# A change to a kernel

A Trainium2 kernel in Tile for eight cores. Each change is traced through the code before it is run; then its result is given, and at the end why.

## The inputs

From the reference program:

~~~python
kernel_name = 'mk_early_fusion_d1_tok_img1024_r4_20f143'
~~~

The reference program's inputs, by name, type and shape, before any split over the cores:

~~~text
x: bfloat16 [16, 256, 64, 2]
txt: bfloat16 [16, 128, 256]
L0_tok_log_dt: bfloat16 [256]
L0_tok_inv_A_real: bfloat16 [256, 64]
L0_tok_A_imag: bfloat16 [256, 64]
L0_tok_B_ri: bfloat16 [256, 64, 2]
L0_attn_rby: bfloat16 [3]
L0_attn_Wq: bfloat16 [256, 256]
L0_attn_bq: bfloat16 [256]
L0_attn_Wk: bfloat16 [256, 256]
L0_attn_bk: bfloat16 [256]
L0_attn_Wv: bfloat16 [256, 256]
L0_attn_bv: bfloat16 [256]
L0_attn_Wo: bfloat16 [256, 256]
L0_attn_bo: bfloat16 [256]
L0_attn_ln_gamma: bfloat16 [256]
L0_attn_ln_beta: bfloat16 [256]
L0_ffn_shared_up: bfloat16 [2, 128, 256]
L0_ffn_shared_down: bfloat16 [2, 256, 128]
L0_ffn_routed_up: bfloat16 [16, 128, 256]
L0_ffn_routed_down: bfloat16 [16, 256, 128]
L0_ffn_router_w: bfloat16 [16, 256]
~~~

## The kernel

This version passes the check below.

~~~python
import math
from contextlib import nullcontext
import numpy as np
import concourse.bass as bass
import concourse.tile as tile
from concourse import mybir
from concourse.masks import make_identity
F32 = mybir.dt.float32
BF = mybir.dt.bfloat16
ACT = mybir.ActivationFunctionType
ALU = mybir.AluOpType
AX = mybir.AxisListType
ALL = ("core_a", "core_b", "hbm")
GROUPS = [list(range(8))]
S = 384
def input_shard_spec():
    return {
        "x": (None, ALL, None, None),
        "txt": (ALL, None, None),
        "L0_tok_log_dt": (ALL,),
        "L0_tok_inv_A_real": (ALL, None),
        "L0_tok_A_imag": (ALL, None),
        "L0_tok_B_ri": (ALL, None, None),
    }
def _pos_table():
    pos = np.zeros((128, 3), np.float64)
    p = np.arange(128)
    pos[:, 0] = 2 * p
    pos[:, 1] = 2 * p + 1
    pos[:, 2] = 256 + p
    i_even = np.arange(0, 256, 2, dtype=np.float64)
    den = np.power(10000.0, 2.0 * i_even / 256)
    t = pos[:, :, None] / den[None, None, :] / (2 * math.pi)
    return t.astype(np.float32)
MROW = np.zeros((128, 4), np.float32)
MROW[:, 0] = np.where(np.arange(128) % 32 >= 16, 0.0, -3e38)
MROW[:, 1] = np.where(np.arange(128) % 32 >= 16, -3.3, 1.65)
MROW[:, 2] = np.where(np.arange(128) % 32 == 16, 0.0, 1.0)
MROW[:, 3] = np.where(np.arange(128) % 32 == 16, -1.0, 0.0)
def kernel(tc, ins, outs):
    nc = tc.nc
    out = outs[0]
    with (
        tc.sbuf_pool(name="const", bufs=1) as cp,
        tc.sbuf_pool(name="small", bufs=6) as sp,
        tc.psum_pool(name="ps", bufs=2) as pp,
    ):
        with tc.sbuf_pool(name="early", bufs=1) as ep:
            st = _early(tc, nc, ins, cp, ep, pp)
        with tc.sbuf_pool(name="work", bufs=2, reuse_waits="tile") as wp:
            _late(tc, nc, out, cp, sp, wp, pp, st)
def _early(tc, nc, ins, cp, ep, pp):
    V, A, G, T = nc.vector, nc.scalar, nc.gpsimd, nc.tensor
    def ps2(dtype=F32):
        if dtype == F32:
            return pp.tile([128, 2, 512], F32, tag="s", name="pss")
        return pp.tile([128, 2, 1024], BF, tag="s", name="psz")
    def psc(dtype=F32):
        if dtype == F32:
            return pp.tile([128, 512], F32, tag="c", name="psc")
        return pp.tile([128, 1024], BF, tag="c", name="psd")
    def ps(dtype=F32):
        if dtype == F32:
            return pp.tile([128, 512], F32, tag="a", name="psa")
        return pp.tile([128, 1024], BF, tag="a", name="psb")
    idb = cp.tile([128, 128], BF, name="idb")
    make_identity(nc, idb[:])
    prm = ep.tile([16, 2, 128], BF, name="prm")
    nc.sync.dma_start(out=prm[:, 0, :], in_=ins["L0_tok_inv_A_real"][:, :].rearrange("(g h) n -> g (h n)", h=2))
    ldt = ep.tile([16, 2], BF, name="ldt")
    nc.sync.dma_start(out=ldt[:], in_=ins["L0_tok_log_dt"][:].rearrange("(g h) -> g h", h=2))
    nc.sync.dma_start(out=prm[:, 1, :], in_=ins["L0_tok_A_imag"][:, :].rearrange("(g h) n -> g (h n)", h=2))
    bri = ep.tile([16, 128, 2], BF, name="bri")
    nc.sync.dma_start(out=bri[:], in_=ins["L0_tok_B_ri"][:, :, :].rearrange("(g h) n r -> g (h n) r", h=2))
    rby = cp.tile([128, 3], BF, name="rby")
    nc.sync.dma_start(out=rby[:], in_=ins["L0_attn_rby"][:].partition_broadcast(128))
    ctn = ep.tile([128, 4, 128], BF, name="ctn")
    nc.sync.dma_start(out=ctn[:], in_=ins["x"][:, :, :, :].rearrange("c (m f) n r -> (c m) f (n r)", f=4))
    t0 = ep.tile([128, 3, 128], F32, name="t0")
    post = nc.inline_tensor(_pos_table(), name="postab")
    nc.sync.dma_start(out=t0[:], in_=post[:, :, :])
    wrm = cp.tile([1, 2], F32, name="wrm")
    V.memset(wrm[:], 0.0)
    A.activation(wrm[:], wrm[:], ACT.Exp)
    wn = {}
    for nm in ("Wq", "Wk", "Wv", "Wo"):
        w = ep.tile([128, 2, 256], BF, name="n" + nm)
        nc.sync.dma_start(out=w[:], in_=ins["L0_attn_" + nm][:, :].rearrange("(o p) i -> p o i", p=128))
        wn[nm] = w
    bqn = ep.tile([8, 32], BF, name="bqn")
    nc.sync.dma_start(out=bqn[:], in_=ins["L0_attn_bq"][:].rearrange("(o d) -> o d", o=8))
    msk = cp.tile([128, 4], F32, name="msk")
    mskd = nc.inline_tensor(MROW, name="mskd")
    nc.sync.dma_start(out=msk[:], in_=mskd[:, :])
    txt = cp.tile([128, 2, 256], BF, name="txt")
    nc.sync.dma_start(out=txt[:], in_=ins["txt"][:, :, :].rearrange("b p d -> p b d"))
    bc = {}
    for nm in ("bv", "bo", "ln_gamma", "ln_beta"):
        w = cp.tile([128, 256], BF, name="c" + nm)
        nc.sync.dma_start(out=w[:], in_=ins["L0_attn_" + nm][:].partition_broadcast(128))
        bc[nm] = w
    rwn = ep.tile([16, 256], BF, name="rwn")
    nc.sync.dma_start(out=rwn[:], in_=ins["L0_ffn_router_w"][:, :])
    wbuf = cp.tile([128, 9216], BF, name="wbuf")
    upn = wbuf[:, 0:4608].rearrange("p (e f) -> p e f", f=256)
    dnn = wbuf[:, 4608:9216].rearrange("p (e u f) -> p e u f", u=2, f=128)
    nc.sync.dma_start(out=upn[:, 0:2, :], in_=ins["L0_ffn_shared_up"][:, :, :].rearrange("r e h -> e r h"))
    nc.sync.dma_start(out=dnn[:, 0:2, :, :], in_=ins["L0_ffn_shared_down"][:, :, :].rearrange("r (p u) e -> p r u e", u=2))
    ruv = ins["L0_ffn_routed_up"][:, :, :].rearrange("r e h -> e r h")
    rdv = ins["L0_ffn_routed_down"][:, :, :].rearrange("r (p u) e -> p r u e", u=2)
    for q in range(4):
        nc.sync.dma_start(out=upn[:, 2 + 4 * q : 6 + 4 * q, :], in_=ruv[:, 4 * q : 4 * q + 4, :])
        nc.sync.dma_start(out=dnn[:, 2 + 4 * q : 6 + 4 * q, :, :], in_=rdv[:, 4 * q : 4 * q + 4, :, :])
    scl = cp.tile([128, 8], F32, name="scl")
    V.tensor_scalar(scl[:, 0:1], rby[:, 2:3], 0.1 * math.sin(2.0 * math.pi * 0.25), 1.0, ALU.mult, ALU.add)
    V.reciprocal(scl[:, 0:1], scl[:, 0:1])
    V.memset(scl[:, 6:7], 0.25)
    ang = ep.tile([128, 3, 256], F32, name="ang")
    pe = cp.tile([128, 3, 256], F32, name="pe")
    ldb = ep.tile([16, 2, 64], BF, name="ldb")
    V.tensor_copy(ldb[:], ldt[:].unsqueeze(2).to_broadcast([16, 2, 64]))
    pkp = ps2(BF)
    pin = [prm[:, 0, :], ldb[:].rearrange("g h n -> g (h n)"), prm[:, 1, :], bri[:, :, 0], bri[:, :, 1]]
    for i, ap in enumerate(pin):
        T.transpose(pkp[:, 0, 16 * i : 16 * i + 16], ap, idb[0:16, 0:16])
    pv = pkp[:, 0, 0:80].rearrange("p (a g) -> p a g", g=16)
    ex = ep.tile([128, 2, 16], F32, name="ex")
    A.activation(ex[:], pv[:, 0:2, :], ACT.Exp)
    B2 = ep.tile([128, 2, 16], F32, name="B2")
    b2i = A.mul(B2[:], pv[:, 3:5, :], 2.0)
    with tc.issue_after(b2i.ins):
        A.activation(ang[:, :, 0::2], t0[:], ACT.Identity, scale=scl[:, 0:1])
        A.activation(ang[:, :, 1::2], t0[:], ACT.Identity, scale=scl[:, 0:1], bias=scl[:, 6:7])
    BIG = 12582912.0
    G.tensor_scalar(pe[:], ang[:], BIG, BIG, ALU.add, ALU.subtract)
    G.tensor_sub(ang[:], ang[:], pe[:])
    P = ep.tile([128, 2, 17, 16], F32, name="P")
    U = ep.tile([128, 2, 16], F32, name="U")
    sq = ep.tile([128, 2, 16], F32, name="sq")
    V.scalar_tensor_tensor(U[:, 0, :], ex[:, 0, :], -0.5, ex[:, 1, :], ALU.mult, ALU.mult)
    V.scalar_tensor_tensor(U[:, 1, :], pv[:, 2, :], 0.5, ex[:, 1, :], ALU.mult, ALU.mult)
    V.tensor_mul(sq[:], U[:], U[:])
    V.tensor_add(sq[:, 0, :], sq[:, 0, :], sq[:, 1, :])
    V.scalar_tensor_tensor(sq[:, 1, :], U[:, 0, :], -2.0, sq[:, 0, :], ALU.mult, ALU.add)
    V.tensor_scalar(sq[:, 1, :], sq[:, 1, :], 1.0, None, ALU.add)
    V.tensor_scalar(sq[:, 0, :], sq[:, 0, :], -1.0, 1.0, ALU.mult, ALU.add)
    V.reciprocal(sq[:, 1, :], sq[:, 1, :])
    V.tensor_mul(P[:, 0, 1, :], sq[:, 0, :], sq[:, 1, :])
    V.scalar_tensor_tensor(P[:, 1, 1, :], U[:, 1, :], 2.0, sq[:, 1, :], ALU.mult, ALU.mult)
    ctp = ps2(BF)
    cv = ctp[:].rearrange("p a f -> p (a f)")[:, 0:512].rearrange("p (r u f) -> p r u f", r=2, u=2)
    for r in range(2):
        for u in range(2):
            for h in range(2):
                T.transpose(cv[64 * h : 64 * h + 64, r, u, :], ctn[:, u * 2 + h, r::2], idb[:])
    ct = ep.tile([128, 16, 2, 16], BF, name="ct")
    for r in range(2):
        A.mul(
            ct[:, :, r, :].rearrange("p (m u) c -> p u m c", u=2),
            cv[:, r].rearrange("p u (c m) -> p u m c", c=16),
            1.0 - 2.0 * r,
        )
    Yb = ep.tile([128, 16, 2, 2, 4, 16], BF, name="Yb")
    G1 = ep.tile([128, 4, 16], F32, name="G1")
    G2 = ep.tile([128, 4, 2, 16], F32, name="G2")
    def products(eng, a, t):
        if t == 0:
            in1 = G1[:, a, :].unsqueeze(2).unsqueeze(3).to_broadcast([128, 16, 2, 16])
        else:
            in1 = G2[:, a].rearrange("p r g -> p g r").unsqueeze(3).to_broadcast([128, 16, 2, 16])
        return eng.tensor_mul(Yb[:, :, t, :, a, :], ct[:], in1)
    G.tensor_copy(G1[:, 0, :], B2[:, 0, :])
    G.tensor_copy(G2[:, 0, 1, :], B2[:, 1, :])
    G.tensor_scalar(G2[:, 0, 0, :], B2[:, 1, :], -1.0, None, ALU.mult)
    products(G, 0, 0)
    products(G, 0, 1)
    Pb = ep.tile([128, 2, 64, 16], BF, name="Pb")
    V.memset(Pb[:, 0, 0:1, :], 1.0)
    V.memset(Pb[:, 1, 0:1, :], 0.0)
    m1 = ep.tile([128, 2, 16, 16], F32, name="m1")
    m2 = ep.tile([128, 2, 16, 16], F32, name="m2")
    def level(k):
        n = 1 << k
        src = P[:, :, 1 : n + 1, :]
        zr = P[:, 0:1, n : n + 1, :].to_broadcast([128, 2, n, 16])
        zi = P[:, 1:2, n : n + 1, :].to_broadcast([128, 2, n, 16])
        V.tensor_mul(m1[:, :, 0:n, :], src, zr)
        V.tensor_mul(m2[:, :, 0:n, :], src, zi)
        dst = (P if n < 16 else Pb)[:, :, n + 1 : 2 * n + 1, :]
        V.tensor_sub(dst[:, 0], m1[:, 0, 0:n, :], m2[:, 1, 0:n, :])
        V.tensor_add(dst[:, 1], m1[:, 1, 0:n, :], m2[:, 0, 0:n, :])
    for k in range(4):
        level(k)
    pbc = A.copy(Pb[:, :, 1:17, :], P[:, :, 1:17, :])
    pebo = cp.tile([128, 3, 256], F32, name="pebo")
    upT = cp.tile([128, 18, 2, 128], BF, name="upT")
    dnT = cp.tile([128, 18, 256], BF, name="dnT")
    def expert_weights(e0, eng=None):
        cpy = A.copy if eng is None else eng.tensor_copy
        for src, dst in ((upn, upT), (dnn, dnT)):
            p = psc(BF)
            for e in range(2):
                for i in range(2):
                    sv = src[:, e0 + e, i * 128 : i * 128 + 128] if src is upn else src[:, e0 + e, i, :]
                    T.transpose(p[:, (e * 2 + i) * 128 : (e * 2 + i + 1) * 128], sv, idb[:])
            if src is upn:
                r = cpy(dst[:, e0 : e0 + 2].rearrange("p e i f -> p (e i f)"), p[:, 0:512])
            else:
                r = cpy(
                    dst[:, e0 : e0 + 2].rearrange("p e (q u) -> p e u q", u=2),
                    p[:, 0:512].rearrange("p (e u q) -> p e u q", e=2, u=2),
                )
        return r
    with tc.issue_after(pbc.ins):
        for e0 in range(0, 12, 2):
            pbc = expert_weights(e0)
    ZZ = ep.tile([128, 4, 2, 16], F32, name="ZZ")
    zt = ep.tile([128, 2, 3, 2, 16], F32, name="zt")
    def zsq(o, z):
        q = zt[:, 0, 0]
        V.tensor_mul(q, z, z)
        V.scalar_tensor_tensor(o[:, 1, :], z[:, 0, :], 2.0, z[:, 1, :], ALU.mult, ALU.mult)
        V.tensor_sub(o[:, 0, :], q[:, 0, :], q[:, 1, :])
    def zmul(o, z, w, n):
        a, b_ = zt[:, 0, 0:n], zt[:, 1, 0:n]
        V.tensor_mul(a, z, w[:, 0:1, :].unsqueeze(1).to_broadcast([128, n, 2, 16]))
        V.tensor_mul(b_, z, w[:, 1:2, :].unsqueeze(1).to_broadcast([128, n, 2, 16]))
        V.tensor_sub(o[0], a[:, :, 0, :], b_[:, :, 1, :])
        V.tensor_add(o[1], a[:, :, 1, :], b_[:, :, 0, :])
    zsq(ZZ[:, 0], P[:, :, 16, :])
    zsq(ZZ[:, 1], ZZ[:, 0])
    zsq(ZZ[:, 2], ZZ[:, 1])
    zmul((ZZ[:, 3:4, 0, :], ZZ[:, 3:4, 1, :]), ZZ[:, 1:2], ZZ[:, 2], 1)
    zmul((G1[:, 1:4, :], G2[:, 1:4, 1, :]), ZZ[:, 1:4], B2[:], 3)
    V.tensor_scalar(G2[:, 1:4, 0, :], G2[:, 1:4, 1, :], -1.0, None, ALU.mult)
    z32 = ep.tile([128, 2, 16], BF, name="z32")
    V.tensor_copy(z32[:], ZZ[:, 0])
    level(4)
    b1 = ep.tile([128, 2, 31, 16], BF, name="b1")
    b2 = ep.tile([128, 2, 31, 16], BF, name="b2")
    V.tensor_mul(b1[:], Pb[:, :, 1:32, :], z32[:, 0:1, :].unsqueeze(2).to_broadcast([128, 2, 31, 16]))
    V.tensor_mul(b2[:], Pb[:, :, 1:32, :], z32[:, 1:2, :].unsqueeze(2).to_broadcast([128, 2, 31, 16]))
    V.tensor_sub(Pb[:, 0, 33:64], b1[:, 0], b2[:, 1])
    V.tensor_add(Pb[:, 1, 33:64], b1[:, 1], b2[:, 0])
    products(G, 1, 0)
    products(V, 2, 0)
    products(V, 3, 0)
    products(G, 1, 1)
    products(V, 2, 1)
    last = products(V, 3, 1)
    Ks = [ep.tile([128, 16, 64], BF, name="Ks%d" % h) for h in range(2)]
    kps = [[ps2()[:, 0, :], ps2()[:, 0, :]], [psc()[:], psc()[:]]]
    for t in range(2):
        for u in range(2):
            kv = [k.rearrange("p (g b) -> p g b", b=64) for k in kps[u]]
            for g in range(8):
                for q, (t_, r, w) in enumerate(((0, 0, 0), (0, 1, 1), (1, 1, 0), (1, 0, 1))):
                    if t_ != t:
                        continue
                    for h in range(2):
                        r0 = 64 * h
                        lmm = T.matmul(
                            kv[h][r0 : r0 + 64, g, :],
                            lhsT=Yb[r0 : r0 + 64, 8 * u + g, t, r].rearrange("p a c -> p (a c)"),
                            rhs=Pb[r0 : r0 + 64, w, :, 8 * u + g],
                            start=(q == 0 and g == 0),
                            stop=(q == 3),
                            skip_group_check=True,
                        )
            if t == 1:
                ksa = A.copy(Ks[0][0:64, 8 * u : 8 * u + 8], kv[0][0:64])
                ksv = V.tensor_copy(Ks[1][64:128, 8 * u : 8 * u + 8], kv[1][64:128])
    ksq = pbc
    with tc.issue_after(ksa.ins):
        sn = A.activation(pe[:], ang[:], ACT.Sin, scale=6.283185)
    with tc.issue_after(sn.ins):
        A.activation(wrm[:], wrm[:], ACT.Exp)
    with tc.issue_after(lmm.ins):
        for e0 in range(12, 18, 2):
            expert_weights(e0, V)
        p = ps2()
        for k in range(10):
            T.matmul(
                p[:, k % 2, :], lhsT=idb[:], rhs=upT[:, 0:2].rearrange("p e i f -> p (e i f)"), start=True, stop=True, skip_group_check=True
            )
    hk = cp.tile([128, 2, 2, 256], BF, name="hk")
    with tc.collective(replica_groups=GROUPS, shared_outs=[hk[:]], sems=1) as cc:
        tot = 0
        for c2 in range(2):
            for h in range(2):
                tot += cc.remote_dma_broadcast_einops(
                    hk[:, c2, h, :],
                    Ks[h][64 * h + c2 : 64 * h + 64 : 2].rearrange("p g b -> p (g b)"),
                    remote_sem=cc.sems[0],
                    rearrange="R (a S) (g b) -> S (R g) (a b)",
                    sizes={"a": 4, "g": 16, "b": 64},
                ) or 16
        cc.wait_inc(cc.sems[0], tot, acquire=[hk[:]])
    with tc.issue_after(last.ins):
        V.tensor_scalar(scl[:, 1:2], rby[:, 0:1], 0.1, 1.0, ALU.mult, ALU.add)
        V.tensor_scalar(scl[:, 4:5], rby[:, 1:2], 1e-6, 1e-5, ALU.mult, ALU.add)
        V.scalar_tensor_tensor(scl[:, 2:3], rby[:, 1:2], 0.05, scl[:, 1:2], ALU.mult, ALU.add)
        V.scalar_tensor_tensor(scl[:, 3:4], rby[:, 2:3], 0.05, scl[:, 1:2], ALU.mult, ALU.add)
        V.scalar_tensor_tensor(scl[:, 2:3], rby[:, 2:3], 0.15, scl[:, 2:3], ALU.mult, ALU.add)
        V.tensor_scalar(scl[:, 5:6], rby[:, 2:3], 0.1 * math.sin(2.0 * math.pi * 0.5), 1.0, ALU.mult, ALU.add)
        V.tensor_scalar(scl[:, 2:3], scl[:, 2:3], 0.25, None, ALU.mult)
    gam = cp.tile([128, 256], F32, name="gam")
    wT = {}
    for nm in ("Wk", "Wq"):
        w = cp.tile([128, 2, 16, 32], BF, name="t" + nm)
        if nm == "Wk":
            V.memset(w[:], 0.0)
        p = ps(BF)
        for o in range(2):
            for i in range(2):
                T.transpose(p[:, i * 256 + o * 128 : i * 256 + o * 128 + 128], wn[nm][:, o, i * 128 : i * 128 + 128], idb[:])
        for i in range(2):
            pv = p[:, i * 256 : i * 256 + 256].rearrange("p (h d) -> p h d", d=16)
            A.copy(w[:, i, :, 0:16], pv)
            if nm == "Wq":
                A.copy(w[:, i, :, 16:32], pv)
        wT[nm] = w
    for nm in ("Wv", "Wo"):
        w = cp.tile([128, 2, 256], BF, name="t" + nm)
        p = ps(BF)
        for o in range(2):
            for i in range(2):
                T.transpose(p[:, i * 256 + o * 128 : i * 256 + o * 128 + 128], wn[nm][:, o, i * 128 : i * 128 + 128], idb[:])
        A.copy(w[:].rearrange("p i o -> p (i o)"), p[:, 0:512])
        wT[nm] = w
    bq2 = ep.tile([8, 2, 2, 16], BF, name="bq2")
    G.tensor_copy(bq2[:], bqn[:].rearrange("o (h d) -> o h d", h=2).unsqueeze(2).to_broadcast([8, 2, 2, 16]))
    bcol = cp.tile([128, 4], F32, name="bcol")
    p = ps(BF)
    for u in range(2):
        T.transpose(p[64 * u : 64 * u + 64, 0:8], bq2[:].rearrange("o h r d -> o (h r d)"), idb[0:8, 0:8])
    for u in range(2):
        V.tensor_copy(bcol[64 * u : 64 * u + 64, :], p[64 * u : 64 * u + 64, u:8:2])
    onesb = cp.tile([128, 128], BF, name="onesb")
    V.memset(onesb[:], 1.0)
    hpw = cp.tile([128, 4], F32, name="hpw")
    G.memset(hpw[:, 0:3], -0.5)
    G.memset(hpw[:, 3:4], 0.5)
    wsq = ep.tile([128, 512], F32, name="wsq")
    wac = ep.tile([128, 1], F32, name="wac")
    wab = ep.tile([128, 1], BF, name="wab")
    cc1 = cp.tile([128, 1], F32, name="cc1")
    with tc.issue_after(ksq.ins):
        A.activation(wsq[:], wn["Wk"][:].rearrange("p o i -> p (o i)"), ACT.Square, accum_out=wac[:])
    V.tensor_scalar(wab[:], wac[:], 1.0 / 256.0, None, ALU.mult)
    p = ps()
    T.matmul(p[:, 0:1], lhsT=onesb[:], rhs=wab[:], start=True, stop=True)
    V.tensor_copy(cc1[:], p[:, 0:1])
    G.tensor_tensor(cc1[:], cc1[:], hpw[:, 3:4], ALU.pow)
    G.tensor_tensor(cc1[:], cc1[:], msk[:, 1:2], ALU.mult)
    rw = cp.tile([128, 2, 16], BF, name="rw")
    p = ps(BF)
    for i in range(2):
        T.transpose(p[:, 16 * i : 16 * i + 16], rwn[:, 128 * i : 128 * i + 128], idb[0:16, 0:16])
    V.tensor_copy(rw[:].rearrange("p i e -> p (i e)"), p[:, 0:32])
    return dict(
        txt=txt, hk=hk, pe=pe, pebo=pebo, bc=bc, scl=scl, gam=gam, wT=wT, bcol=bcol, cc1=cc1, rw=rw, upn=upn, dnn=dnn, wbuf=wbuf,
        idb=idb, onesb=onesb, hpw=hpw, msk=msk, ps=ps, ps2=ps2, psc=psc, upT=upT, dnT=dnT, ksv=ksv, last=last,
    )
class _Ordered:
    def __init__(self, tc, eng):
        self.tc, self.eng, self.on = tc, eng, False
    def _pin(self, ins):
        return self.tc.keep_in_program_order(ins) if self.on else ins
    def matmul(self, *a, **k):
        return self._pin(self.eng.matmul(*a, **k))
    def transpose(self, *a, **k):
        return self._pin(self.eng.transpose(*a, **k))
def _late(tc, nc, out, cp, sp, wp, pp, st_):
    V, A, G = nc.vector, nc.scalar, nc.gpsimd
    T = _Ordered(tc, nc.tensor)
    txt, hk, pe, pebo, bc, scl, gam, wT, bcol, cc1, rw, upn, dnn, wbuf, idb, onesb, hpw, msk, ps, ps2, psc, upT, dnT, ksv, last = (
        st_[k]
        for k in "txt hk pe pebo bc scl gam wT bcol cc1 rw upn dnn wbuf idb onesb hpw msk ps ps2 psc upT dnT ksv last".split()
    )
    QT = [cp.tile([128, 4, S], BF, name="QT%d" % b) for b in range(2)]
    KT = [cp.tile([128, 4, S], BF, name="KT%d" % b) for b in range(2)]
    Vp = [cp.tile([128, 3, 16, 17], BF, name="Vp%d" % b) for b in range(2)]
    xr = [cp.tile([128, 3, 256], F32, name="xr%d" % b) for b in range(2)]
    hb = [cp.tile([128, 3, 256], F32, name="hb%d" % b) for b in range(2)]
    h2 = [cp.tile([128, 3, 256], F32, name="h2%d" % b) for b in range(2)]
    xb1 = [cp.tile([128, 3, 256], BF, name="xb1%d" % b) for b in range(2)]
    xT2 = [cp.tile([128, 2, S], BF, name="xT2%d" % b) for b in range(2)]
    osb = [cp.tile([128, 3, 256], BF, name="osb%d" % b) for b in range(2)]
    gB = [cp.tile([128, 3, 16, 128], BF, name="gB%d" % b) for b in range(2)]
    gd = [nc.dram_tensor("gd%d" % b, [3, 16, 128], BF) for b in range(2)]
    sums = cp.tile([128, 2, 3, 16], F32, name="sums")
    for b in range(2):
        V.memset(Vp[b][:, :, :, 16:17], 1.0)
    def stats(src, eps, nm):
        st = sp.tile([128, 6], F32, name="st" + nm)
        mv = sp.tile([128, 2], F32, name="mv" + nm)
        rs = sp.tile([128, 1], F32, name="rs" + nm)
        V.bn_stats(st[:], src)
        V.bn_aggr(mv[:], st[:])
        G.tensor_scalar(rs[:], mv[:, 1:2], eps, None, ALU.add)
        pw = G.tensor_tensor(rs[:], rs[:], hpw[:, 0:1], ALU.pow)
        return mv, rs, pw
    xss = {}
    def ln1(jobs):
        n = len(jobs)
        srcs = [txt[:, b, :] if t == 2 else hk[:, b, t, :] for b, t in jobs]
        st = sp.tile([128, 2, 6], F32, name="st1")
        mv = sp.tile([128, 2, 2], F32, name="mv1")
        rs = sp.tile([128, 2], F32, name="rs1")
        nm = sp.tile([128, 2], F32, name="nm1")
        for k in range(n):
            first = V.bn_stats(st[:, k, :], srcs[k])
        for k in range(n):
            V.bn_aggr(mv[:, k, :], st[:, k, :])
        G.tensor_scalar(rs[:, 0:n], mv[:, 0:n, 1], 1e-5, None, ALU.add)
        pw = G.tensor_tensor(rs[:, 0:n], rs[:, 0:n], hpw[:, 0:n], ALU.pow)
        onact = [k for k, j in enumerate(jobs) if j in ((0, 1), (1, 0), (1, 1))]
        for k in onact:
            V.scalar_tensor_tensor(nm[:, k : k + 1], mv[:, k, 0:1], -1.0, rs[:, k : k + 1], ALU.mult, ALU.mult)
        def apply():
            for k, (b, t) in enumerate(jobs):
                xs = sp.tile([128, 256], F32, name="xs")
                if k in onact:
                    A.activation(xs[:], srcs[k], ACT.Identity, scale=rs[:, k : k + 1], bias=nm[:, k : k + 1])
                else:
                    V.tensor_scalar(xs[:], srcs[k], mv[:, k, 0:1], rs[:, k : k + 1], ALU.subtract, ALU.mult)
                r = (G if b == 1 and t < 2 else V).tensor_add(xb1[b][:, t, :], xs[:], pe[:, t, :])
                xss[b, t] = (xs, srcs[k])
            return r
        return first, pw, apply
    def ln1_rest(b, t):
        xs, src = xss[b, t]
        G.tensor_add(xr[b][:, t, :], xs[:], pebo[:, t, :])
        G.tensor_add(hb[b][:, t, :], src, bc["ln_beta"][:])
    xme = []
    def qkv(b):
        xT = wp.tile([128, 2, S], BF, name="xT")
        xmb = wp.tile([128, 2], BF, name="xmb")
        if b == 0:
            xp = [ps(BF), ps(BF)]
        else:
            xq = psc(BF)
            xp = [xq[:, 0:S], xq[:, S : 2 * S]]
        for t in (2, 0, 1):
            for i in range(2):
                T.transpose(xp[i][:, t * 128 : t * 128 + 128], xb1[b][:, t, i * 128 : i * 128 + 128], idb[:])
        if b == 0:
            xt0 = A.copy(xT[:, 0, :], xp[0][:, 0:S])
            V.tensor_copy(xT[:, 1, :], xp[1][:, 0:S])
            yield xt0
            xmp, kbp = ps(), ps()
        else:
            V.tensor_copy(xT[:].rearrange("p i s -> p (i s)"), xq[:, 0 : 2 * S])
            xmp = psc()
            kbp = xmp[:, 8:16]
        for i in range(2):
            for k, t in enumerate((2, 0, 1)):
                T.matmul(
                    xmp[:, i : i + 1],
                    lhsT=xb1[b][:, t, i * 128 : i * 128 + 128],
                    rhs=onesb[:, 0:1],
                    start=(i == 0 and k == 0),
                    stop=(k == 2),
                    skip_group_check=True,
                )
        V.tensor_scalar(xmb[:], xmp[:, 0:2], -1.0 / S, None, ALU.mult)
        if b == 1:
            yield 0
        for g in range(4):
            for i in range(2):
                T.matmul(
                    kbp[:, g : g + 1],
                    lhsT=wT["Wk"][:, i, 4 * g : 4 * g + 4, :].rearrange("p h d -> p (h d)"),
                    rhs=xmb[:, i : i + 1],
                    start=(g == 0 and i == 0),
                    stop=(i == 1),
                    skip_group_check=True,
                )
        kbs = wp.tile([128, 4], F32, name="kbs")
        V.tensor_scalar(kbs[:], kbp[:, 0:4], cc1[:], scl[:, 2:3], ALU.add, ALU.mult)
        def proj(nm, g, p):
            for i in range(2):
                T.matmul(
                    p,
                    lhsT=wT[nm][:, i, 4 * g : 4 * g + 4, :].rearrange("p h d -> p (h d)"),
                    rhs=xT[:, i, :],
                    start=(i == 0),
                    stop=(i == 1),
                )
        def qev(g, p):
            return V.tensor_scalar(QT[b][:, g, :], p, bcol[:, g : g + 1], msk[:, 0:1], ALU.add, ALU.max)
        def kev(g, p):
            V.tensor_scalar(KT[b][:, g, :], p, scl[:, 2:3], kbs[:, g : g + 1], ALU.mult, ALU.add)
        def vpr(t0, t1, p):
            n = t1 - t0
            for t in range(t0, t1):
                for i in range(2):
                    T.matmul(
                        p[:, (t - t0) * 256 : (t - t0) * 256 + 256],
                        lhsT=xT[:, i, t * 128 : t * 128 + 128],
                        rhs=wT["Wv"][:, i, :],
                        start=(t == t0 and i == 0),
                        stop=(i == 1),
                        skip_group_check=True,
                    )
            return V.scalar_tensor_tensor(
                Vp[b][:, t0:t1, :, 0:16],
                p[:, 0 : n * 256].rearrange("p (t h d) -> p t h d", t=n, d=16),
                scl[:, 5:6],
                bc["bv"][:].rearrange("p (h d) -> p h d", d=16).unsqueeze(1).to_broadcast([128, n, 16, 16]),
                ALU.mult,
                ALU.add,
            )
        if b == 0:
            for g in range(2):
                pq = ps2()[:, 0, 0:S]
                proj("Wq", g, pq)
                qev(g, pq)
                pk_ = psc()[:, 0:S]
                proj("Wk", g, pk_)
                A.activation(KT[b][:, g, :], pk_, ACT.Identity, scale=scl[:, 2:3], bias=kbs[:, g : g + 1])
            for nm, ev in (("Wq", qev), ("Wk", kev)):
                p = ps()[:, 0:S]
                proj(nm, 2, p)
                ev(2, p)
            yield
            vpr(0, 2, psc())
            xme.append(vpr(2, 3, ps()))
            yield
            for nm, ev in (("Wq", qev), ("Wk", kev)):
                p = ps()[:, 0:S]
                proj(nm, 3, p)
                ev(3, p)
        else:
            yield 0
            for g in range(4):
                if g == 3:
                    vpr(0, 2, ps())
                    yield 1
                    vpr(2, 3, ps())
                    yield 1
                for nm, ev in (("Wk", kev), ("Wq", qev)):
                    p = ps()[:, 0:S]
                    proj(nm, g, p)
                    ev(g, p)
                    yield 1
        yield 0
    def true_max(b):
        V.tensor_scalar(KT[b][:], KT[b][:], msk[:, 2:3], msk[:, 3:4], ALU.mult, ALU.add)
        mx = wp.tile([128, 3, 16], F32, name="mx", bufs=1)
        for t in range(3):
            for hp in range(8):
                sp = ps2()
                for d in range(2):
                    h = hp * 2 + d
                    g, j = h // 4, h % 4
                    T.matmul(
                        sp[:, d, 0:S],
                        lhsT=QT[b][32 * j : 32 * j + 16, g, t * 128 : t * 128 + 128],
                        rhs=KT[b][32 * j : 32 * j + 16, g, :],
                        start=True,
                        stop=True,
                    )
                V.reduce_max(mx[:, t, 2 * hp : 2 * hp + 2], sp[:, :, 0:S], axis=AX.X)
        ng = wp.tile([128, 3, 16], BF, name="ng", bufs=1)
        V.tensor_copy(ng[:], mx[:])
        np_ = ps(BF)
        for t in range(3):
            T.transpose(np_[0:16, t * 128 : t * 128 + 128], ng[:, t, :], idb[:])
        ngT = wp.tile([16, S], BF, name="ngT", bufs=1)
        V.tensor_copy(ngT[:], np_[0:16, 0:S])
        for g in range(4):
            nc.sync.dma_start(out=QT[b][16:128:32, g, :], in_=ngT[4 * g : 4 * g + 4, :])
    acc = {}
    def blocks(m, jp):
        for k in range(8):
            c, d = k // 2, k % 2
            g, t = divmod(4 * m + c, 3)
            yield c, d, g, 2 * jp + d, t
    def logits(b, q, m, jp, nr=32):
        E = wp.tile([128, 2, 4, 128], BF, name="E", bufs=6)
        sp_ = ps2()
        for c, d, g, j, t in blocks(m, jp):
            T.matmul(
                sp_[:, d, c * 128 : c * 128 + 128],
                lhsT=KT[b][32 * j : 32 * j + nr, g, t * 128 : t * 128 + 128],
                rhs=QT[b][32 * j : 32 * j + nr, g, q * 128 : q * 128 + 128],
                start=True,
                stop=True,
                skip_group_check=True,
            )
        A.activation(E[:].rearrange("p d c k -> p d (c k)"), sp_[:], ACT.Exp)
        return E
    def values(b, q, m, jp, E):
        if m == 0 and jp == 0:
            acc[b, q] = psc()
        av = acc[b, q][:, 0:272].rearrange("p (h d) -> p h d", d=17)
        for c, d, g, j, t in blocks(m, jp):
            T.matmul(
                av[:, 4 * g + j, :],
                lhsT=E[:, d, c, :],
                rhs=Vp[b][:, t, 4 * g + j, :],
                start=(m == 0 and jp == 0 and c == 0 and d == 0),
                stop=(t == 2),
                skip_group_check=True,
            )
    def finish(b, t):
        av = acc[b, t][:, 0:272].rearrange("p (h d) -> p h d", d=17)
        V.tensor_copy(sums[:, b, t, :], av[:, :, 16])
        rc = wp.tile([128, 16], F32, name="rc")
        V.reciprocal(rc[:], sums[:, b, t, :])
        O = wp.tile([128, 16, 16], BF, name="O")
        V.tensor_mul(O[:], av[:, :, 0:16], rc[:].unsqueeze(2).to_broadcast([128, 16, 16]))
        yield
        op = ps(BF)
        for u in range(2):
            T.transpose(op[:, u * 128 : u * 128 + 128], O[:, 8 * u : 8 * u + 8, :].rearrange("p h d -> p (h d)"), idb[:])
        OT = wp.tile([128, 2, 128], BF, name="OT")
        V.tensor_copy(OT[:].rearrange("p u q -> p (u q)"), op[:, 0:256])
        yield
        p = ps()
        y = wp.tile([128, 256], F32, name="y", bufs=3)
        for i in range(2):
            T.matmul(p[:, 0:256], lhsT=OT[:, i, :], rhs=wT["Wo"][:, i, :], start=(i == 0), stop=(i == 1))
        V.tensor_add(y[:], p[:, 0:256], xr[b][:, t, :])
        mv, rs, _ = stats(y[:], scl[:, 4:5], "b")
        V.scalar_tensor_tensor(y[:], y[:], mv[:, 0:1], gam[:], ALU.subtract, ALU.mult)
        V.scalar_tensor_tensor(h2[b][:, t, :], y[:], rs[:], hb[b][:, t, :], ALU.mult, ALU.add)
        mv, rs, _ = stats(h2[b][:, t, :], 1e-5, "c")
        xc = wp.tile([128, 256], BF, name="xc")
        V.tensor_scalar(xc[:], h2[b][:, t, :], mv[:, 0:1], rs[:], ALU.subtract, ALU.mult)
        yield
        xp = ps(BF)
        for i in range(2):
            T.transpose(xp[:, i * 128 : i * 128 + 128], xc[:, i * 128 : i * 128 + 128], idb[:])
        V.tensor_copy(xT2[b][:, :, t * 128 : t * 128 + 128], xp[:, 0:256].rearrange("p (i q) -> p i q", i=2))
        yield
        if t > 0:
            yield from router(b, (0, 0, 2)[t], t + 1)
    def attn_exact(b):
        true_max(b)
        for q in range(3):
            for m in range(3):
                for jp in range(2):
                    values(b, q, m, jp, logits(b, q, m, jp, 17))
            for _ in finish(b, q):
                pass
    def attn(second, fill):
        units = [(b, q, m, jp) for b in range(2) for q in range(3) for m in range(3) for jp in range(2)]
        plan = {}
        ready = []
        for n, u in enumerate(units + [None] * 3):
            if u is not None:
                ready.append((*u, logits(*u)))
            if n == 1:
                T.on = True
                second()
                next(fill)
                next(rest0)
            if n >= 2:
                next(fill, None)
            todo = plan.pop(n, [])
            if n >= 3:
                done = ready.pop(0)
                values(*done)
                if done[2:4] == (2, 1):
                    gen = finish(*done[0:2])
                    next(gen)
                    for d in (2, 3, 8, 9, 14):
                        plan.setdefault(n + d, []).append(gen)
            for gen in todo:
                next(gen, None)
            if n >= 3:
                next(fill, None)
        T.on = False
        for n in sorted(plan):
            for gen in plan[n]:
                next(gen, None)
    def router(b, t0, t1):
        n = t1 - t0
        c0, c1 = t0 * 128, t1 * 128
        rp = ps()
        for t in range(n):
            for i in range(2):
                T.matmul(
                    rp[:, 16 * t : 16 * t + 16],
                    lhsT=xT2[b][:, i, c0 + t * 128 : c0 + t * 128 + 128],
                    rhs=rw[:, i, :],
                    start=(t == 0 and i == 0),
                    stop=(i == 1),
                    skip_group_check=True,
                )
        lg = wp.tile([128, 3, 20], F32, name="lg")
        V.memset(lg[:, :, 16:20], -3e38)
        V.tensor_copy(lg[:, 0:n, 0:16], rp[:, 0 : 16 * n].rearrange("p (t e) -> p t e", e=16))
        m8 = wp.tile([128, 3, 8], F32, name="m8")
        rep = wp.tile([128, 3, 20], F32, name="rep")
        ex = wp.tile([128, 3, 16], F32, name="ex")
        dn = wp.tile([128, 3, 16], F32, name="dn")
        rm = wp.tile([128, 3], F32, name="rm")
        gp = wp.tile([128, 3, 16], BF, name="gp")
        for t in range(n):
            V.max(m8[:, t, :], lg[:, t, 0:16])
        exn, dnn_ = ex[:, 0:n, :], dn[:, 0:n, :]
        V.tensor_sub(exn, lg[:, 0:n, 0:16], m8[:, 0:n, 0:1].to_broadcast([128, n, 16]))
        A.activation(exn, exn, ACT.Tanh, scale=0.5)
        V.memset(m8[:, 0:n, 4:8], -3e38)
        for t in range(n):
            V.match_replace(rep[:, t, :], m8[:, t, :], lg[:, t, :], 3e38)
        V.tensor_tensor(rep[:, 0:n, 0:16], rep[:, 0:n, 0:16], lg[:, 0:n, 0:16], ALU.not_equal)
        V.tensor_scalar(dnn_, exn, -1.0, 1.0, ALU.mult, ALU.add)
        V.reciprocal(dnn_, dnn_)
        V.scalar_tensor_tensor(exn, exn, 1.0, dnn_, ALU.add, ALU.mult)
        V.reduce_sum(rm[:, 0:n], exn, axis=AX.X)
        V.tensor_mul(exn, exn, rep[:, 0:n, 0:16])
        V.reciprocal(rm[:, 0:n], rm[:, 0:n])
        V.tensor_mul(gp[:, 0:n, :], exn, rm[:, 0:n].unsqueeze(2).to_broadcast([128, n, 16]))
        yield
        gtp = ps(BF)
        for t in range(n):
            T.transpose(gtp[0:16, t * 128 : t * 128 + 128], gp[:, t, :], idb[:])
        gT = wp.tile([16, S], BF, name="gT")
        V.tensor_copy(gT[:, c0:c1], gtp[0:16, 0 : n * 128])
        nc.sync.dma_start(
            out=gd[b][t0:t1].rearrange("t e c -> e t c"), in_=gT[:, c0:c1].rearrange("e (t c) -> e t c", c=128)
        )
        nc.sync.dma_start(out=gB[b][:, t0:t1], in_=gd[b][t0:t1].partition_broadcast(128))
    def moe(b, t0, t1):
        n = (t1 - t0) * 128
        c0, c1 = t0 * 128, t1 * 128
        per = {384: 2, 256: 4, 128: 8}[n]
        fo = [psc() for _ in range((t1 - t0 + 1) // 2)]
        for e in range(0, 18, per):
            k = min(per, 18 - e)
            u = ps2()
            for i in range(k):
                if per == 2:
                    o = u[:, i, 0:S]
                else:
                    o = u[:].rearrange("p a f -> p (a f)")[:, i * n : i * n + n]
                for d in range(2):
                    T.matmul(o, lhsT=upT[:, e + i, d, :], rhs=xT2[b][:, d, c0:c1], start=(d == 0), stop=(d == 1), skip_group_check=True)
            ac = wp.tile([128, 1024], BF, name="ac", bufs=4)
            av = ac[:, 0 : k * n].rearrange("p (k c) -> p k c", c=n)
            if per == 2:
                A.activation(av, u[:, :, 0:S], ACT.Gelu)
            else:
                A.activation(ac[:, 0 : k * n], u[:].rearrange("p a f -> p (a f)")[:, 0 : k * n], ACT.Gelu)
            i0 = max(0, 2 - e)
            if i0 < k:
                a4 = av[:, i0:k].rearrange("p k (t c) -> p k t c", c=128)
                V.tensor_mul(a4, a4, gB[b][:, t0:t1, e + i0 - 2 : e + k - 2, :].rearrange("p t e c -> p e t c"))
            for i in range(k):
                for t in range(t1 - t0):
                    T.matmul(
                        fo[t // 2][:, (t % 2) * 256 : (t % 2) * 256 + 256],
                        lhsT=av[:, i, t * 128 : t * 128 + 128],
                        rhs=dnT[:, e + i, :],
                        start=(e == 0 and i == 0 and t % 2 == 0),
                        stop=(e + i == 17),
                        skip_group_check=True,
                    )
        for t in range(t1 - t0):
            V.tensor_add(osb[b][:, t0 + t, :], fo[t // 2][:, (t % 2) * 256 : (t % 2) * 256 + 256], h2[b][:, t0 + t, :])
    def send(b, t0=0, t1=3):
        n = t1 - t0
        ev = wp.tile([128, 8, n * 256], BF, name="ev%d" % n, bufs=1)
        with tc.collective(replica_groups=GROUPS, shared_outs=[ev[:]], sems=1) as cc:
            cc.remote_dma_broadcast_einops(
                ev[:], osb[b][:, t0:t1, :].rearrange("p t f -> p (t f)"), remote_sem=cc.sems[0], repeat="R p f -> S p R f"
            )
            cc.wait_inc(cc.sems[0], 16, acquire=[ev[:]])
        ov = out[:, :, :].rearrange("(R c) s d -> c s R d", c=2)
        for t in range(t0, t1):
            k = (t - t0) * 256
            dst = ov[b, 256:384] if t == 2 else ov[b, t:256:2]
            nc.sync.dma_start(out=dst, in_=ev[:, :, k : k + 256])
    def flags():
        ok = wp.tile([128, 96], F32, name="ok")
        cnt = wp.tile([128, 1], F32, name="cnt")
        cntb = wp.tile([128, 2], BF, name="cntb")
        call = cp.tile([128, 8, 2], BF, name="call")
        fl = cp.tile([1, 1], mybir.dt.int32, name="fl")
        fs = cp.tile([1, 1], F32, name="fs")
        sm = sums[:].rearrange("p b q h -> p (b q h)")
        V.memset(cntb[:], 0.0)
        V.tensor_scalar(ok[:], sm, 1e-25, None, ALU.is_ge)
        V.scalar_tensor_tensor(ok[:], sm, 1e32, ok[:], ALU.is_le, ALU.mult)
        V.reduce_sum(cnt[:], ok[:], axis=AX.X)
        V.tensor_copy(cntb[:, 0:1], cnt[:])
        with tc.collective(replica_groups=GROUPS, shared_outs=[call[:]], sems=1) as cc:
            cc.remote_dma_broadcast_einops(call[:], cntb[:], remote_sem=cc.sems[0], repeat="R p f -> S p R f")
            cc.wait_inc(cc.sems[0], 16, acquire=[call[:]])
        p = ps()
        T.matmul(p[0:1, 0:16], lhsT=onesb[:, 0:1], rhs=call[:].rearrange("p r f -> p (r f)"), start=True, stop=True)
        V.reduce_sum(fs[:], p[0:1, 0:16], axis=AX.X)
        V.tensor_scalar(fl[:], fs[:], 8.0 * 128.0 * 96.0 - 0.5, None, ALU.is_lt)
        return fl
    with tc.issue_after(last.ins):
        apply2 = ln1(((0, 2), (1, 2)))[2]
    with tc.issue_after(ksv.ins):
        apply2()
    first, _, apply0 = ln1(((0, 0), (0, 1)))
    apply0()
    with tc.issue_after(first.ins):
        p = ps2()
        for k in range(12):
            T.matmul(
                p[:, k % 2, :], lhsT=idb[:], rhs=upT[:, 0:2].rearrange("p e i f -> p (e i f)"), start=True, stop=True, skip_group_check=True
            )
    _, pw1, apply1 = ln1(((1, 0), (1, 1)))
    rest0 = qkv(0)
    xt0 = next(rest0)
    with tc.issue_after(xt0.ins):
        xb1i = apply1()
    next(rest0)
    with tc.issue_after(xb1i.ins):
        G.tensor_scalar(gam[:], bc["ln_gamma"][:], scl[:, 3:4], None, ALU.mult)
        G.tensor_add(pebo[:], pe[:], bc["bo"][:].unsqueeze(1).to_broadcast([128, 3, 256]))
    def second():
        next(rest0)
        with tc.issue_after(xb1i.ins):
            for b in range(2):
                for t in range(3):
                    ln1_rest(b, t)
    attn(second, qkv(1))
    fl = flags()
    moe(0, 0, 3)
    send(0)
    moe(1, 0, 2)
    send(1, 0, 2)
    moe(1, 2, 3)
    send(1, 2, 3)
    rv = nc.values_load(fl[0:1, 0:1], min_val=0, max_val=1)
    with tc.If(rv > 0):
        for b in range(2):
            attn_exact(b)
            moe(b, 0, 3)
            send(b)
~~~

## The check

Each version is built for the chip and then run in the instruction-level simulator with its race detector on. The run must end, and the outputs must be finite and agree with the reference within bounds. A version can fail by a data race, a semaphore race, a deadlock, NaN or inf, wrong values, a read of memory that it has not written, or a refusal by the build. The simulator fills memory that was never written with NaN and refuses most reads of bytes that still belong to an earlier tile. Tile gives a tile its slot at its first write; tiles of one tag take their slots in the order in which the code first writes them, while other ready work may be reordered; a deadlock over slots is found when the kernel is built. The race detector takes semaphore waits and drains, with what follows from them, as order. Queue order serves between TensorE's matmuls and transposes, except in the row-tile case below; on another engine it does not order a compute instruction's write after an earlier compute instruction's read, whatever the distance. It also counts as data races, when nothing orders them, two engines on one PSUM bank and 32-partition quadrant, reads included; two matmuls from different row tiles of one tiling mode into one bank and quadrant; and two Pool instructions in which different Q7 cores both read or both write the same 16 partitions, the cores being counted from each operand's start partition. A wait on an engine's compute instruction covers its earlier compute instructions. Most reads of SBUF or PSUM bytes last written under another tensor's name are refused, padding included.

## Change 1, to the kernel above

~~~diff
--- before.py
+++ after.py
@@ -5,6 +5,7 @@
 import concourse.tile as tile
 from concourse import mybir
 from concourse.masks import make_identity
+from concourse.libnrt import PhysicalAddress, get_dma_mask_from_physical, logical_to_physical_core_id
 F32 = mybir.dt.float32
 BF = mybir.dt.bfloat16
 ACT = mybir.ActivationFunctionType
@@ -763,19 +764,38 @@
                     )
         for t in range(t1 - t0):
             V.tensor_add(osb[b][:, t0 + t, :], fo[t // 2][:, (t % 2) * 256 : (t % 2) * 256 + 256], h2[b][:, t0 + t, :])
-    def send(b, t0=0, t1=3):
-        n = t1 - t0
-        ev = wp.tile([128, 8, n * 256], BF, name="ev%d" % n, bufs=1)
-        with tc.collective(replica_groups=GROUPS, shared_outs=[ev[:]], sems=1) as cc:
-            cc.remote_dma_broadcast_einops(
-                ev[:], osb[b][:, t0:t1, :].rearrange("p t f -> p (t f)"), remote_sem=cc.sems[0], repeat="R p f -> S p R f"
-            )
-            cc.wait_inc(cc.sems[0], 16, acquire=[ev[:]])
+    def store(b, t0, t1, ev):
         ov = out[:, :, :].rearrange("(R c) s d -> c s R d", c=2)
         for t in range(t0, t1):
             k = (t - t0) * 256
             dst = ov[b, 256:384] if t == 2 else ov[b, t:256:2]
             nc.sync.dma_start(out=dst, in_=ev[:, :, k : k + 256])
+    def send_all(b):
+        ev = wp.tile([128, 8, 768], BF, name="ev3", bufs=1)
+        with tc.collective(replica_groups=GROUPS, shared_outs=[ev[:]], sems=1) as cc:
+            cc.remote_dma_broadcast_einops(
+                ev[:], osb[b][:].rearrange("p t f -> p (t f)"), remote_sem=cc.sems[0], repeat="R p f -> S p R f"
+            )
+            cc.wait_inc(cc.sems[0], 16, acquire=[ev[:]])
+        store(b, 0, 3, ev)
+    def send(cc, sem, ev, b, t0, t1):
+        src = osb[b][:, t0:t1, :].rearrange("p t f -> p (t f)")
+        for arm in tc.SwitchCoreId([mybir.EngineType.Pool, mybir.EngineType.SP], n=256):
+            rank = arm.logical % 8
+            ranks = [logical_to_physical_core_id(arm.logical - rank + r, arm.node_id_4, trn_type="TRN2") for r in range(8)]
+            pa = PhysicalAddress.from_phys(ranks[0])
+            masks = [get_dma_mask_from_physical(p, ranks[0]) for p in ranks]
+            cc.remote_dma(
+                ev[:, rank, :],
+                src,
+                remote_sem=sem,
+                pid=pa.pnc,
+                routing_id=pa.rid,
+                dma_engine_mask=masks[rank],
+            )
+            if rank == 0:
+                cc.wait_inc(sem, sum(bin(m).count("1") for m in masks), acquire=[ev[:]])
+                store(b, t0, t1, ev)
     def flags():
         ok = wp.tile([128, 96], F32, name="ok")
         cnt = wp.tile([128, 1], F32, name="cnt")
@@ -826,15 +846,16 @@
                     ln1_rest(b, t)
     attn(second, qkv(1))
     fl = flags()
-    moe(0, 0, 3)
-    send(0)
-    moe(1, 0, 2)
-    send(1, 0, 2)
-    moe(1, 2, 3)
-    send(1, 2, 3)
+    evs = [wp.tile([128, 8, n * 256], BF, name="ev%d" % n, bufs=1) for n in (3, 2, 1)]
+    with tc.collective(replica_groups=GROUPS, shared_outs=[v[:] for v in evs], sems=4) as cc:
+        passed = cc.remote_sem_update_broadcast(cc.sems[3]).ins.remote_sem_inc()
+        for i, part in enumerate(((0, 0, 3), (1, 0, 2), (1, 2, 3))):
+            moe(*part)
+            send(cc, cc.sems[i], evs[i], *part)
+        cc.wait_inc(cc.sems[3], passed, acquire=[evs[2][:]])
     rv = nc.values_load(fl[0:1, 0:1], min_val=0, max_val=1)
     with tc.If(rv > 0):
         for b in range(2):
             attn_exact(b)
             moe(b, 0, 3)
-            send(b)
+            send_all(b)
~~~

### Trace

1. The diff, hunk by hunk.
 - Import: three physical-addressing helpers.
 - `store`: the old DMA loop with `ev` passed in.
 - `send_all`: the old full broadcast, tag `ev3`, source `osb[b]`, one semaphore, wait 16.
 - `send`: switches on core id over Pool and SP with 256 arms. Each arm sends `osb[b][:, t0:t1]` into `ev[:, rank, :]` on `ranks[0]`. The rank 0 arm alone waits and stores.
 - Tail: three `ev` tiles first, then one collective with four semaphores around three `moe`/`send` pairs, and a final wait on `sems[3]`.
 - Fallback: calls `send_all`.

2. Space and tags. Do the three tiles add bytes? `ev3` is 8 x 768 x 2 = 12288 bytes per partition, `ev2` is 8192, `ev1` is 4096. All three tags existed at `bufs=1` with those sizes, so the pool does not grow. `send_all` names `ev3` again. Its first tile in the fallback needs `evs[0]` released, and the second needs the first released. The last accesses of `evs[0]` are the arm of part 0 and its stores, all traced before the `tc.If`. No tile waits on a later tile of its own tag.

3. Shapes. Part 0 has n = 3: the source is [128, 768] and the target `ev[:, rank, :]` is [128, 768]. Part 1 has n = 2: [128, 512] into [128, 8, 512]. Part 2 has n = 1: [128, 256] into [128, 8, 256]. Both operands are BF in SBUF, so no cast is asked of the DMA.

4. Slots and ranks. For `arm.logical` = 0, rank = 0 and `ranks` starts from logical 0. For 5, rank = 5 and `arm.logical - rank + r` again runs 0..7. For 255, rank = 7 and the base is 248. Sender r writes slot r of its own base core. Slots 0..7 are disjoint and together cover the tile. The old form wrote slot R from rank R, and `ov` splits batch as `(R c)`, so the store finds the same data at the same index.

5. Semaphore count. Can rank 0 pass its wait before every slot has landed? The sender uses `masks[rank]`, and the wait totals the set bits over all eight masks. The Trainium skill's DMA page states that each participating engine posts its own +1 after its data, and that only the full count means landed. The slowest source dimension is 128 partitions, which divides among 1, 2, 4, 8 or 16 engines. The old broadcast waited 16 for eight senders, which agrees with two engines per sender and one increment per engine. The printed sum therefore follows the same rule for whatever masks the helper returns. How an odd mask width would be handled is not printed.

6. Sharing of semaphores. Part i uses `cc.sems[i]`, i = 0, 1, 2, so an early part 1 arrival cannot fill the part 0 count. Cores 1..7 receive no increments on those three and wait on none of them. `sems[3]` takes only the entry broadcast, and its wait uses the amount returned in `passed`. No wait can be met by two kinds of increment.

7. Is a peer allowed to write rank 0's `ev` early? All three tiles are in `shared_outs` of the collective, opened before the first `moe`. The readiness exchange belongs to the collective, as for the old sends, and its lines are not printed. Before the collective no live tile overlaps the slots, and each slot is written only once inside it. Part 1 does not reuse part 0's bytes, so rank 0's stores from `evs[0]` race with no later arrival.

8. Store after arrival. In the rank 0 arm `cc.wait_inc(sem, ..., acquire=[ev[:]])` precedes `store`, whose DMAs are issued on SP. The switch names both Pool and SP, so the acquire on one and the reads on the other lie within the same arm. The read of `ev` depends on the acquire of `ev`, and Tile makes that wait.

9. Deadlock. Part 0: rank 0 waits for eight senders. Each sender needs `moe(0,0,3)`, which needs `gB[0]`. The SP DMAs that fill `gB` are traced in `router`, before the switch, and the switch is scheduled as one unit. Part 1 and part 2 need `gB[1]`, whose DMAs are also traced before `flags()`. Could SP on rank 0 sit in arm 0 while its own `gB[1]` DMA lies behind it? Even so, arm 0 waits only for part 0 senders, whose send needs nothing from part 1. Peers need rank 0 for readiness at entry, for its `sems[3]` broadcast, which is traced before the first `moe`, and for the `hk` and flag exchanges, which are traced before the collective. The graph has no cycle.

10. Final wait. `cc.wait_inc(cc.sems[3], passed, acquire=[evs[2][:]])` runs on every core. On rank 0 the acquire comes after the part 2 stores have read `evs[2]`, and Tile tracks that write-after-read. On cores 1..7 nothing reads `evs` at all, so unwritten bytes there are never read. In the fallback all cores load the same `fl`, because `call` is summed over all ranks, so `send_all` is entered by all or none.

11. WAR on `osb`. The fallback `moe` rewrites `osb[b]`, which an arm's remote DMA read. The operand `src` is an ordinary tracked access of the tile, so the rewrite follows its completion. `osb[1]` in parts 1 and 2 uses t = 0..1 and t = 2, which are disjoint.

12. Who writes `out`? Rank 0 stores, for b = 0, rows 256..383, even rows and odd rows below 256, and the same for b = 1. That covers every row for all 16 batches. Cores 1..7 now write nothing to `out` on the normal path, where each formerly wrote a full copy. Does the check read their copies? The check text says the outputs must agree with the reference and does not state per-core copies; no output shard spec is printed. From the printed lines, a complete output exists at rank 0. This stays open and is the chief risk. If every copy were compared, unwritten DRAM would appear as NaN.

13. Weighing. Counts, slots, tags and waits close. The riskiest new access is SP's read of `ev` on rank 0 after seven remote cores and rank 0 itself have written it, closed by `cc.wait_inc(sem, sum(...), acquire=[ev[:]])` with a separate semaphore per part. What remains is the rank-0-only output, and the unprinted behaviour of the core switch inside an open collective. The forecast is a pass, with moderate confidence.

Verdict before the run: it passes the check (chance of passing: 64 in 100).

### Result

The version passed the check.

## Why change 1 passed

A near version read memory that it had not written, or went out of bounds:

~~~text
concourse.bass_interp.WorkerFailure: Worker process crashed during simulation: 3 (exit code 1), 4 (exit code 1), 7 (exit code 1)
Worker 3 raised RuntimeError: Attempt to read data for sbuf tensor ev3_1931 (id: 252) accessed memory that's potentially conflicting with
- Pb_217 (line 178, id: 40)
- m1_220 (line 181, id: 41)
- m2_221 (line 182, id: 42)
~~~

From that version to this one:

~~~diff
--- before.py
+++ after.py
@@ -781,5 +781,5 @@
     def send(cc, sem, ev, b, t0, t1):
         src = osb[b][:, t0:t1, :].rearrange("p t f -> p (t f)")
-        for arm in tc.SwitchCoreId([mybir.EngineType.Pool], n=256):
+        for arm in tc.SwitchCoreId([mybir.EngineType.Pool, mybir.EngineType.SP], n=256):
             rank = arm.logical % 8
             ranks = [logical_to_physical_core_id(arm.logical - rank + r, arm.node_id_4, trn_type="TRN2") for r in range(8)]
@@ -796,5 +796,5 @@
             if rank == 0:
                 cc.wait_inc(sem, sum(bin(m).count("1") for m in masks), acquire=[ev[:]])
-        store(b, t0, t1, ev)
+                store(b, t0, t1, ev)
     def flags():
         ok = wp.tile([128, 96], F32, name="ok")
~~~

The easiest place to break is `ev` on the seven cores that receive nothing. Each arm pushes into `ranks[0]` only, so on the other cores the bytes of `ev` are never written under that name. The code and the message decide the case: only the core that receives may read `ev`.

In this version `store(b, t0, t1, ev)` stands inside `if rank == 0:`, after the `cc.wait_inc` naming `ev`, and SP is among the switched engines, so SP's DMAs can sit in the arm. By default `wait_inc` holds no engine; rank 0's later reads of `ev` wait for the count. Each part has its own semaphore and its own slot per sender.

The near version switched Pool only and stored after the loop, on every core. The join pads the other arms up to rank 0's total, so the count could be met there without data. Worker 3 then failed reading `ev3_1931`, whose bytes still belonged to `Pb_217`, `m1_220` and `m2_221`; workers 4 and 7 also crashed, likely on the same read. With the store in the rank 0 arm that read does not exist on those cores. No chip run of either version is shown.

The trace in hindsight. The forecast was right. Step 12 decided it: only rank 0 stores, and its rows cover the output. Step 10 adds that elsewhere "nothing reads `evs` at all".

Step 6 is false in "receive no increments on those three": the join pads those cores up to rank 0's total. Its "wait on none of them" is false too, since the end of the kernel waits for every announced count. Step 8 is false in "the acquire on one": `wait_inc` runs on no engine, and the SP reads wait. Step 10 is false in "runs on every core": it is a declaration that executes nothing.

Steps 5 and 7 left mask widths and the readiness exchange open, and step 13 the switch; the pass settles them for the simulator, as it does step 12's doubt whether the other cores must write `out`.

To carry over. When a broadcast becomes a push to one core, check that every read of the receive buffer sits in that core's arm, on an engine the switch names, since a count padded at the join brings no data to the others.
